# A change to a kernel

A Trainium2 kernel in raw Bass. Each change is traced through the code before it is run; then its result is given, and at the end why.

## The inputs

From the reference program:

~~~python
kernel_name = 'mk_adj_seq_d1_adj_r2_938e06'
~~~

The reference program's inputs, by name, type and shape:

~~~text
x: float32 [4096, 128]
adj: int32 [4096, 4096]
L0_gnn_w_qkv: float32 [128, 384]
L0_gnn_w_proj: float32 [128, 128]
L0_gnn_b_proj: float32 [128]
L0_gnn_w1: float32 [128, 512]
L0_gnn_b1: float32 [512]
L0_gnn_w2: float32 [512, 128]
L0_gnn_b2: float32 [128]
L0_gnn_g1: float32 [128]
L0_gnn_be1: float32 [128]
L0_gnn_g2: float32 [128]
L0_gnn_be2: float32 [128]
~~~

## The kernel

This version passes the check below. Parts that the changes do not touch are left out, as marked.

~~~python
from contextlib import ExitStack
import concourse.bass as bass
from concourse import mybir
ALU = mybir.AluOpType
ACT = mybir.ActivationFunctionType
AX = mybir.AxisListType
F32 = mybir.dt.float32
BF16 = mybir.dt.bfloat16
I32 = mybir.dt.int32
U32 = mybir.dt.uint32
P = 128
BANK = 512
HEADS = 8
# ... lines 14 to 21 stand in the diff
        self.rounds = -(-slots // 8)
        self.cands = 8 * chunks
def graph_layer(nc, x, adj, w_qkv, w_proj, b_proj, w1, b1, w2, b2, g1, be1, g2, be2, out):
    N, D = x.shape
    FF = w1.shape[1]
    HD = D // HEADS
    SCALE = float(HD) ** -0.5
    TILES = N // P
    GROUP = BANK // P
    GROUPS = TILES // GROUP
    CHUNKS = N // BANK
# ... lines 33 to 45 stand in the diff
        if isinstance(s, int):
# ... lines 47 to 50 left out
    with ExitStack() as ctx:
        def sb(name, shape, dt=F32):
            return ctx.enter_context(nc.sbuf_tensor(name, shape, dt))
        def psum(name):
            return ctx.enter_context(nc.psum_tensor(name, [P, BANK], F32))
        def sem(name):
            return ctx.enter_context(nc.semaphore(name))
        w_qkv_sb = sb("w_qkv_sb", [P, 3 * D])
        w_proj_sb = sb("w_proj_sb", [P, D])
# ... lines 60 to 66 stand in the diff
        ones_row = sb("ones_row", [1, P])
        ones_col = sb("ones_col", [P, 1])
        eps_col = sb("eps_col", [P, 1])
        ident = sb("ident", [P, P])
        head_mask = sb("head_mask", [P, HEADS])
        fold_weights = sb("fold_weights", [P, FOLDS, P], BF16)
# ... lines 73 to 80 stand in the diff
        mask_bias = sb("mask_bias", [P, N], BF16)
        scores = sb("scores", [P, N])
# ... lines 83 to 90 stand in the diff
        row_sum = sb("row_sum", [P, 1])
        inv_sum_d = sb("inv_sum_d", [P, 1])
        attn_d = sb("attn_d", [P, D])
# ... lines 94 to 96 left out
        x_grp = [group_buf(scores, b, 1).rearrange("p (t d) -> p t d", t=GROUP) for b in range(2)]
        x_nrm = [group_buf(scores, 2 + b, 1).rearrange("p (t d) -> p t d", t=GROUP) for b in range(2)]
        h_t = [group_buf(scores, 4 + b, 1) for b in range(2)]
        q_stage = [group_buf(scores, 6 + b, 1) for b in range(2)]
        kv_stage = [group_buf(probs_flat, 2 * b, 2).rearrange("p (t d) -> p t d", t=GROUP) for b in range(2)]
        stat6 = [sb(f"stat6_{b}", [P, GROUP, 6]) for b in range(2)]
        mean_var = [sb(f"mean_var{b}", [P, GROUP, 2]) for b in range(2)]
        std = [sb(f"std{b}", [P, GROUP]) for b in range(2)]
        rstd = [sb(f"rstd{b}", [P, GROUP]) for b in range(2)]
        adj_sb = [sb(f"adj_sb{b}", [P, N], I32) for b in range(2)]
        nonzero = sb("nonzero", [P, N], BF16)
# ... lines 108 to 115 stand in the diff
        fold = sb("fold", [P, MAX_SLOTS], I32)
# ... lines 117 to 123 stand in the diff
        dense_needed = sb("dense_needed", [1, 1], I32)
        gathered = [sb(f"gathered{b}", [P, RING_SLOTS[b], 2 * D]) for b in range(2)]
# ... lines 126 to 142 left out
        e_rstd = sb("e_rstd", [P, 1])
# ... lines 144 to 150 stand in the diff
        ps_s, ps_t = ps_d[0:2], ps_d[2:4]
        ps_f, ps_attn, ps_proj, ps_norm = ps_d
        ps_o = psum("ps_o")
# ... lines 154 to 159 stand in the diff
        dve_past = sem("dve_past")
        pool_past = sem("pool_past")
        x_in = [sem("x_in0"), sem("x_in1")]
        p_stat6_made = sem("p_stat6_made")
        p_stats_made = sem("p_stats_made")
        p_std_made = sem("p_std_made")
        p_rstd_made = sem("p_rstd_made")
        p_norm_made = sem("p_norm_made")
        p_norm_turned = sem("p_norm_turned")
        p_h_made = sem("p_h_made")
        p_kv_ready = [sem("p_kv_ready0"), sem("p_kv_ready1")]
        p_kv_kept = [sem("p_kv_kept0"), sem("p_kv_kept1")]
        p_q_ready = sem("p_q_ready")
        p_q_kept = sem("p_q_kept")
        p_keys_ready = sem("p_keys_ready")
        p_keys_kept = sem("p_keys_kept")
        p_values_kept = sem("p_values_kept")
        kv_stored = [sem("kv_stored0"), sem("kv_stored1")]
        q_stored = [sem("q_stored0"), sem("q_stored1")]
        adj_in = [sem("adj_in0"), sem("adj_in1")]
        squares_made = sem("squares_made")
        nonzero_made = sem("nonzero_made")
# ... lines 182 to 207 left out
        d_adj_in = sem("d_adj_in")
        d_q_in = sem("d_q_in")
        d_bias_made = sem("d_bias_made")
        d_q_turned = sem("d_q_turned")
        d_q_kept = sem("d_q_kept")
        d_q_pack = sem("d_q_pack")
# ... lines 214 to 219 left out
        d_turned_kept = [sem("d_turned_kept0"), sem("d_turned_kept1")]
# ... lines 221 to 226 stand in the diff
        bias_ready = sem("bias_ready")
        bias_kept = sem("bias_kept")
# ... lines 229 to 244 left out
        e_y_made = sem("e_y_made")
# ... lines 246 to 253 stand in the diff
        TURNS = TILES // GROUP
# ... lines 255 to 262 left out
        adj_tiles = adj.rearrange("(t p) n -> p t n", p=P)
        adj_rows = adj.rearrange("(t p) n -> p t n", p=HEAVY)
        out_tiles = out.rearrange("(t p) d -> p t d", p=P)
        def one(tiles, t):
            return tiles[:, bass.ds(t, 1), :].rearrange("p a n -> p (a n)")
# ... lines 268 to 279 left out
        def is_early(s, n):
            return isinstance(s, int) and s < n
# ... lines 282 to 291 left out
        def _(sp):
            x_groups = x.rearrange("(g t p) d -> g p t d", t=GROUP, p=P)
            kv_groups = kv_dram.rearrange("(g t p) d -> g p t d", t=GROUP, p=P)
# ... lines 295 to 317 stand in the diff
                    if not last:
                        sp.wait_ge(p_norm_made, g + 1)
                        sp.dma_start(x_grp[b], group(x_groups, g + 2)).then_inc(x_in[b], 16)
                    sp.wait_ge(p_kv_kept[0], g + 1)
                    sp.wait_ge(p_kv_kept[1], g + 1)
                    sp.dma_start(group(kv_groups, g), kv_stage[b]).then_inc(kv_stored[b], 16)
# ... lines 324 to 332 stand in the diff
            sp.dma_start(q_rows_d[:], q_dram[0:P, :]).then_inc(d_q_in, 16)
            for s in range(2):
                sp.dma_start(q_tile[s][:], one(q_tiles, s)).then_inc(q_in[s], 16)
# ... lines 336 to 361 left out
            with sp.If(sp.value_load(dense_needed[0:1, 0:1], min_val=0, max_val=P) > 0):
# ... lines 363 to 377 stand in the diff
            nc.gpsimd.memset(light_rows[:], 1.0).then_inc(const_step, 1)
            nc.gpsimd.memset(fold_weights[:].rearrange("p k q -> p (k q)"), 0.0).then_inc(const_step, 1)
            nc.gpsimd.iota(position_low, [[0, 2], [1, BANK // 2]], base=0, channel_multiplier=0
# ... lines 381 to 393 stand in the diff
                ins = nc.gpsimd.affine_select(out=fold_weights[:, k, :], in_=fold_weights[:, k, :],
                                              compare_op=ALU.not_equal, fill=float(BANK << k), base=0,
                                              pattern=[[-1, P]], channel_multiplier=1)
            ins.then_inc(consts_made, 1)
            nc.gpsimd.tensor_copy(position[:, 0, :], position_low).then_inc(consts_made, 1)
            nc.gpsimd.tensor_copy(position[:, 1, :], position_high).then_inc(consts_made, 1)
            for k in range(FOLDS):
                ins = nc.gpsimd.memset(fold_bit[:, k:k + 1], (BANK << k) + BANK - 1)
            ins.then_inc(consts_made, 1)
# ... lines 403 to 414 stand in the diff
            def project_pair(i):
                for b in range(2):
                    g = 2 * i + b
                    pool.wait_ge(p_kv_kept[0], g + 1)
                    pool.wait_ge(p_kv_kept[1], g + 1)
                    pool.sem_inc(pool_past, 1)
                    nc.gpsimd.tensor_copy(values[:, bass.ds(g * GROUP, GROUP), :], kv_stage[b][:, :, D:2 * D]
                                          ).then_inc(p_values_kept, 1)
# ... lines 423 to 429 left out
            def gather(s, b, r):
# ... lines 431 to 434 left out
                for j in range(kind_of(s).slots):
                    pool.indirect_dma_start(gathered[b][:, j, :], None, kv_dram,
                                            bass.IndirectOffsetOnAxis(ap=index[b][:, j:j + 1], axis=0),
                                            bounds_check=N - 1, oob_is_err=False).then_inc(kv_in[b], 16)
# ... lines 439 to 454 stand in the diff
                            pe.wait_ge(p_kv_kept[half], g)
                        for u in range(HALF):
                            t = half * HALF + u
                            mm = nc.tensor.matmul(ps_t[half][:, u * 2 * D:(u + 1) * 2 * D],
# ... lines 459 to 464 stand in the diff
                        mm = nc.tensor.matmul(ps_o[:, t * P:(t + 1) * P], h_t[b][:, t * P:(t + 1) * P],
                                              w_qkv_sb[:, 0:D], start=True, stop=True)
                    mm.then_inc(p_q_ready, 1)
                    if not (first and b == 0):
# ... lines 469 to 477 stand in the diff
            pe.wait_ge(p_keys_kept, GROUPS)
            def codes(s):
                if is_early(s, 1):
                    pe.wait_ge(bias_kept, 1)
# ... lines 482 to 489 left out
                mm.then_inc(codes_ready, 1)
            def sum_slots(s):
# ... lines 492 to 497 stand in the diff
                                          start=(j == 0), stop=(j == slots - 1))
                mm.then_inc(sum_ready, 1)
# ... lines 500 to 532 left out
            def dense_scores(k, first=False):
                pe.wait_ge(d_q_pack, k + 1)
                for c in range(CHUNKS):
                    if c >= BANKS:
                        pe.wait_ge(d_scores_masked, k * CHUNKS + c - BANKS + 1)
                    nc.tensor.matmul(ps_d[c % BANKS][:], q_pack[:].rearrange("p j r -> p (j r)"),
                                     keys_t[:, c * BANK:(c + 1) * BANK], start=True, stop=True
                                     ).then_inc(d_scores_ready, 1)
            def dense_turn(k):
                pe.wait_ge(d_probs_made, k + 1)
                for j in range(TURNS):
                    if j >= BANKS:
                        pe.wait_ge(d_turned_kept[j % 2], k * (TURNS // 2) + (j - BANKS) // 2 + 1)
                    for u in range(GROUP):
# ... lines 547 to 566 stand in the diff
            dense_scores(0)
# ... lines 568 to 580 stand in the diff
                    sum_slots(s - 1)
# ... lines 582 to 599 left out
            nc.tensor.matmul(ps_e[0:1, 0:1], too_many[:], ones_col[:], start=True, stop=True).then_inc(flag_summed, 1)
            pe.wait_ge(flag_made, 1)
            with pe.If(pe.value_load(dense_needed[0:1, 0:1], min_val=0, max_val=P) > 0):
# ... lines 603 to 651 stand in the diff
                return entries, entries.bitcast(BF16)[:, 0:N // PARTS], nonzero[:, at:at + N // PARTS]
            def square(s, b, r, q):
                if q == 0:
                    act.wait_ge(adj_in[b], 16 * (r + 1))
                entries, squares, _ = part_of(b, q)
                nc.scalar.activation(squares, entries, ACT.Square).then_inc(squares_made, 1)
            def sign(s, b, q):
                act.wait_ge(squares_made, ACT_PARTS * s + q + 1)
                if q == 0 and not is_early(s, 1):
                    act.wait_ge(codes_ready, s)
                _, squares, marks = part_of(b, q)
                nc.scalar.activation(marks, squares, ACT.Sign).then_inc(nonzero_made, 1)
            def square_all(s):
                for q in range(ACT_PARTS):
                    square(s, s % 2, s // 2, q)
# ... lines 667 to 672 stand in the diff
            def tail_std(n):
                act.wait_ge(e_stats_made, n + 1)
                nc.scalar.activation(e_std[:], e_mean_var[:, 1:2], ACT.Sqrt, bias=eps_col[:]).then_inc(e_std_made, 1)
# ... lines 676 to 685 left out
            def dense_exp(k):
                act.wait_ge(d_neg_max, k + 1)
                nc.scalar.activation(scores[:], scores[:], ACT.Exp, bias=neg_max[:], scale=SCALE,
                                     accum_out=row_sum[:]).then_inc(d_probs_made, 1)
            def dense_keep(k):
                for j in range(0, TURNS, 2):
# ... lines 692 to 699 stand in the diff
            dense_exp(0)
            for b in range(2):
                act.wait_ge(kv_stored[b], 16 * (GROUPS // 2))
            act.wait_ge(p_values_kept, GROUPS)
# ... lines 704 to 711 stand in the diff
# ... lines 712 to 736 left out
# ... lines 737 to 749 stand in the diff
                    tail_gelu(TILES + t)
        @block.vector
        def _(dve):
# ... lines 753 to 759 stand in the diff
                dve.wait_ge(x_in[b], 16 * (r + 1))
                for t in range(GROUP):
                    ins = nc.vector.bn_stats(stat6[b][:, t, :], x_grp[b][:, t, :])
                ins.then_inc(p_stat6_made, 1)
                dve.wait_ge(p_stat6_made, g + 1)
                dve.sem_inc(dve_past, 1)
                for t in range(GROUP):
                    ins = nc.vector.bn_aggr(mean_var[b][:, t, :], stat6[b][:, t, :])
                ins.then_inc(p_stats_made, 1)
            def keep(g, b, r, first):
                dve.wait_ge(p_kv_ready[0], g + 1)
                if not first:
                    dve.wait_ge(kv_stored[b], 16 * r)
                    dve.wait_ge(p_values_kept, g - 1)
                nc.vector.tensor_copy(kv_stage[b][:, 0:HALF, :].rearrange("p t d -> p (t d)"), ps_t[0][:]
                                      ).then_inc(p_kv_kept[0], 1)
                dve.wait_ge(p_q_ready, g + 1)
# ... lines 777 to 813 stand in the diff
                if not is_early(s, 1):
# ... lines 815 to 820 stand in the diff
                dve.sem_inc(dve_past, 1)
                for c in range(kind.chunks):
                    nc.vector.max(cand[:, 8 * c:8 * c + 8], ps_c[:, c::kind.chunks]).then_inc(cands_found, 1)
# ... lines 824 to 833 left out
            def note_candidates(s):
# ... lines 835 to 841 left out
                nc.vector.tensor_tensor(worst_cand[:, 0:kind.chunks], worst_cand[:, 0:kind.chunks],
# ... lines 843 to 850 stand in the diff
# ... lines 851 to 935 left out
            def finish_attention(s):
# ... lines 937 to 940 left out
                ins = nc.vector.tensor_tensor(attn[:].rearrange("p (h d) -> p h d", d=HD),
                                              ps_a[:, 0:D].rearrange("p (h d) -> p h d", d=HD),
                                              inv_sum[:].unsqueeze(2).broadcast_to([P, HEADS, HD]), ALU.mult)
# ... lines 944 to 950 stand in the diff
                dve.wait_ge(xt_in, 16 * (n + 1))
                nc.vector.tensor_tensor(x_tile[:], x_tile[:], bias_all[:, 0:D], ALU.add).then_inc(e_x_biased, 1)
# ... lines 953 to 973 left out
            def tail_end(n, b):
                dve.wait_ge(e_x2_biased, n + 1)
                dve.wait_ge(e_ff2_ready, n + 1)
# ... lines 977 to 987 stand in the diff
                    dve.sem_inc(dve_past, 1)
                for c in range(CHUNKS):
                    dve.wait_ge(d_scores_ready, k * CHUNKS + c + 1)
                    dve.sem_inc(dve_past, 1)
                    nc.vector.tensor_tensor_reduce(
                        scores[:, c * BANK:(c + 1) * BANK], ps_d[c % BANKS][:], mask_bias[:, c * BANK:(c + 1) * BANK],
                        1.0, MASKED, ALU.add, ALU.max, chunk_max[:, c:c + 1]).then_inc(d_scores_masked, 1)
                dve.wait_ge(d_scores_masked, (k + 1) * CHUNKS)
                nc.vector.tensor_reduce(row_max[:], chunk_max[:], AX.X, ALU.max).then_inc(d_row_max, 1)
                dve.wait_ge(d_row_max, k + 1)
                nc.vector.tensor_scalar(neg_max[:], row_max[:], -SCALE, None, ALU.mult).then_inc(d_neg_max, 1)
            def dense_keep(k):
                for j in range(1, TURNS, 2):
                    dve.wait_ge(d_probs_turned, k * TURNS + j + 1)
                    nc.vector.tensor_copy(probs_t[:, j * GROUP:(j + 1) * GROUP, :].rearrange("p a b -> p (a b)"),
# ... lines 1003 to 1018 stand in the diff
# ... lines 1019 to 1026 left out
                decode_low(s)
# ... lines 1028 to 1052 stand in the diff
                rounds = kind_of(c).rounds if ahead else 0
# ... lines 1054 to 1117 left out
            nc.vector.tensor_reduce(too_many[:], worst[:], AX.X, ALU.max).then_inc(flag_summed, 1)
            dve.wait_ge(flag_summed, 2)
            nc.vector.tensor_copy(dense_needed[:], ps_e[0:1, 0:1]).then_inc(flag_made, 1)
            dve.wait_ge(flag_made, 1)
# ... lines 1122 to 1135 stand in the diff
def kernel(**inputs):
# ... lines 1137 to 1149 left out
~~~

## The check

Each version is built for the chip and then run in the instruction-level simulator with its race detector on. The run must end, and the outputs must be finite and agree with the reference within bounds. A version can fail by a data race, a semaphore race, a deadlock, NaN or inf, wrong values, a read of memory that it has not written, or a refusal by the build. The simulator fills memory that was never written with NaN and refuses most reads of bytes that still belong to an earlier tile. The race detector takes semaphore waits and drains, with what follows from them, as order. Queue order serves between TensorE's matmuls and transposes, except in the row-tile case below; on another engine it does not order a compute instruction's write after an earlier compute instruction's read, whatever the distance. It also counts as data races, when nothing orders them, two engines on one PSUM bank and 32-partition quadrant, reads included; two matmuls from different row tiles of one tiling mode into one bank and quadrant; and two Pool instructions in which different Q7 cores both read or both write the same 16 partitions, the cores being counted from each operand's start partition. A wait on an engine's compute instruction covers its earlier compute instructions. Most reads of SBUF or PSUM bytes last written under another tensor's name are refused, padding included.

## Change 1, to the kernel above

~~~diff
--- before.py
+++ after.py
@@ -14,8 +14,8 @@
 EPS = 1e-5
 MASKED = -1e30
 FAR = 1 << 20
-HEAVY = 32
-PACK = P // HEAVY
+HEAVY = P // HEADS
+PARTS_OF_TILE = P // HEAVY
 class Kind:
     def __init__(self, chunks, slots):
         self.chunks, self.slots = chunks, slots
@@ -33,13 +33,11 @@
     FB = FF // P
     FOLDS = N // BANK
     assert D == P and FOLDS == 8 and FF == BANK
-    PASSES = HEADS // PACK
-    PACK_D = PACK * HD
     NARROW = Kind(4, 12)
-    EARLY = [Kind(8, 32), Kind(8, 24), Kind(8, 24)] + 4 * [Kind(4, 16)] + [NARROW]
+    EARLY = [Kind(16, 32), Kind(8, 24), Kind(8, 24)] + 4 * [Kind(4, 16)] + [NARROW]
     MAX_SLOTS = max(k.slots for k in EARLY)
     RING_SLOTS = [max(k.slots for k in EARLY[b::2]) for b in range(2)]
-    MAX_CANDS = 64
+    MAX_CANDS = max(k.cands for k in EARLY)
     def kind_of(s):
         return EARLY[s] if isinstance(s, int) and s < len(EARLY) else NARROW
     def gathers_until(s, b, r):
@@ -60,7 +58,6 @@
         w1_sb = sb("w1_sb", [P, FF])
         w2_sb = sb("w2_sb", [P, FB, D])
         norm_cols = sb("norm_cols", [P, 4])
-        bias_rows = sb("bias_rows", [1, 2 * D])
         bias_all = sb("bias_all", [P, 2 * D])
         b1_blocks = sb("b1_blocks", [FB, P])
         block_cols = sb("block_cols", [FB, FB, P])
@@ -73,8 +70,9 @@
         position = sb("position", [1, 2, BANK], BF16)
         ones_bf = sb("ones_bf", [1, P], BF16)
         fold_bit = sb("fold_bit", [P, FOLDS], I32)
-        pack_mask = sb("pack_mask", [P, PACK])
-        pack_rows = sb("pack_rows", [P, HEAVY])
+        pack_mask = sb("pack_mask", [P, HEADS])
+        PLACE = P - HEAVY
+        place = sb("place", [P, PLACE + P])
         light_rows = sb("light_rows", [P, 1])
         keys_t = sb("keys_t", [P, N])
         values = sb("values", [P, TILES, D])
@@ -83,8 +81,8 @@
         probs_t = sb("probs_t", [P, TILES, P])
         q_rows_d = sb("q_rows_d", [P, D])
         q_t = sb("q_t", [P, P])
-        q_pack = sb("q_pack", [P, PACK, HEAVY])
-        packed = sb("packed", [P, PACK, HD])
+        q_pack = sb("q_pack", [P, HEADS, HEAVY])
+        packed = sb("packed", [P, HEADS, HD])
         chunk_max = sb("chunk_max", [P, CHUNKS])
         row_max = sb("row_max", [P, 1])
         neg_max = sb("neg_max", [P, 1])
@@ -108,8 +106,8 @@
         cand = sb("cand", [P, MAX_CANDS])
         cand_int = sb("cand_int", [P, MAX_CANDS], I32)
         spread = sb("spread", [P, MAX_CANDS, FOLDS], I32)
-        spread_rest = [sb(f"spread_rest{r}", [P, MAX_CANDS * FOLDS], I32) for r in range(2)]
-        position_low, position_high = spread_rest[0][0:1, 0:BANK], spread_rest[1][0:1, 0:BANK]
+        spread_rest = sb("spread_rest", [P, MAX_CANDS * FOLDS], I32)
+        position_low, position_high = spread_rest[0:1, 0:BANK], spread_rest[0:1, BANK:2 * BANK]
         found = sb("found", [P, MAX_SLOTS])
         found_int = sb("found_int", [P, MAX_SLOTS], I32)
         low = sb("low", [P, MAX_SLOTS], I32)
@@ -117,7 +115,7 @@
         column = sb("column", [P, MAX_SLOTS])
         slot_bias = [sb(f"slot_bias{b}", [P, MAX_SLOTS]) for b in range(2)]
         index = [sb(f"index{b}", [P, MAX_SLOTS], U32) for b in range(2)]
-        worst_cand = sb("worst_cand", [P, 8])
+        worst_cand = sb("worst_cand", [P, max(k.chunks for k in EARLY)])
         worst_found = sb("worst_found", [P, 1])
         worst = sb("worst", [P, 2])
         too_many = sb("too_many", [P, 1])
@@ -144,7 +142,8 @@
         x2_bias = [sb(f"x2_bias{b}", [P, D]) for b in range(2)]
         x2_norm = sb("x2_norm", [P, D])
         h2_t = sb("h2_t", [P, P])
-        gelu = sb("gelu", [P, FF])
+        gelu = mask_bias[:, 0:2 * FF].bitcast(F32)
+        bias_rows = mask_bias[0:1, 0:4 * D].bitcast(F32)
         y_tile = sb("y_tile", [P, D])
         BANKS = 4
         ps_d = [psum(f"ps_d{b}") for b in range(BANKS)]
@@ -154,6 +153,8 @@
         ps_e = psum("ps_e")
         ps_c = psum("ps_c")
         ps_a = psum("ps_a")
+        w_qkv_in = sem("w_qkv_in")
+        norm_in = sem("norm_in")
         weights_in = sem("weights_in")
         consts_made = sem("consts_made")
         const_step = sem("const_step")
@@ -221,6 +222,7 @@
         d_out_ready = sem("d_out_ready")
         d_inv_sum = sem("d_inv_sum")
         d_packed = sem("d_packed")
+        ident_made = sem("ident_made")
         d_unpacked = sem("d_unpacked")
         d_attn_made = sem("d_attn_made")
         xt_in = sem("xt_in")
@@ -246,8 +248,8 @@
         y_stored = sem("y_stored")
         flag_summed = sem("flag_summed")
         flag_made = sem("flag_made")
-        WEIGHT_LOADS = 4 + 4 + 3
-        CONSTS = 13
+        WEIGHT_LOADS = 3 + 3
+        CONSTS = 12
         PARTS = 4
         ACT_PARTS = 3
         HALF = GROUP // 2
@@ -295,23 +297,20 @@
             q_groups = q_dram.rearrange("(g t p) d -> g p t d", t=GROUP, p=P)
             def group(of, g):
                 return of[bass.ds(g, 1)].rearrange("a p t d -> p (a t) d")
-            for b in range(2):
-                sp.dma_start(x_grp[b], x_groups[b]).then_inc(x_in[b], 16)
-            sp.dma_start(w_qkv_sb[:], w_qkv).then_inc(weights_in, 16)
+            sp.dma_start(x_grp[0], x_groups[0]).then_inc(x_in[0], 16)
+            sp.dma_start(w_qkv_sb[:], w_qkv).then_inc(w_qkv_in, 16)
+            sp.dma_start(x_grp[1], x_groups[1]).then_inc(x_in[1], 16)
             for i, v in enumerate((g1, be1, g2, be2)):
-                sp.dma_start(norm_cols[:, i:i + 1], v.rearrange("(p a) -> p a", a=1)).then_inc(weights_in, 16)
+                sp.dma_start(norm_cols[:, i:i + 1], v.rearrange("(p a) -> p a", a=1)).then_inc(norm_in, 16)
             sp.dma_start(w_proj_sb[:], w_proj).then_inc(weights_in, 16)
             sp.dma_start(w1_sb[:], w1).then_inc(weights_in, 16)
             sp.dma_start(w2_sb[:], w2.rearrange("(b p) d -> p b d", p=P)).then_inc(weights_in, 16)
             sp.dma_start(bias_rows[:, 0:D], b_proj.rearrange("(a d) -> a d", a=1)).then_inc(weights_in, 16)
             sp.dma_start(bias_rows[:, D:2 * D], b2.rearrange("(a d) -> a d", a=1)).then_inc(weights_in, 16)
             sp.dma_start(b1_blocks[:], b1.rearrange("(f p) -> f p", p=P)).then_inc(weights_in, 16)
-            for s in range(2):
-                sp.dma_start(adj_sb[s][:], one(adj_tiles, s)).then_inc(adj_in[s], 16)
             def load_packed(rows):
-                for j in range(PACK):
+                for j in range(HEADS):
                     sp.dma_start(adj_landing[j * HEAVY:(j + 1) * HEAVY, :], rows).then_inc(d_adj_in, 16)
-            load_packed(adj[0:HEAVY, :])
             def project_pair(i, last=False):
                 for b in range(2):
                     g = 2 * i + b
@@ -324,9 +323,13 @@
                     sp.wait_ge(p_q_kept, g + 1)
                     sp.dma_start(group(q_groups, g), q_stage[b].rearrange("p (t d) -> p t d", t=GROUP)
                                  ).then_inc(q_stored[b], 16)
-            with sp.Fori(0, GROUPS // 2 - 1) as i:
+            project_pair(0)
+            sp.dma_start(adj_sb[0][:], one(adj_tiles, 0)).then_inc(adj_in[0], 16)
+            with sp.Fori(1, GROUPS // 2 - 1) as i:
                 project_pair(i)
+            load_packed(adj[0:HEAVY, :])
             project_pair(GROUPS // 2 - 1, True)
+            sp.dma_start(adj_sb[1][:], one(adj_tiles, 1)).then_inc(adj_in[1], 16)
             for b in range(2):
                 sp.wait_ge(q_stored[b], 16 * (GROUPS // 2))
                 sp.wait_ge(kv_stored[b], 16 * (GROUPS // 2))
@@ -363,15 +366,19 @@
                 with sp.Fori(0, TILES) as t:
                     sp.wait_ge(d_q_turned, t + 1)
                     sp.dma_start(q_rows_d[:], one(q_tiles, t)).then_inc(d_q_in, 16)
-                    for i in range(PACK):
-                        sp.wait_ge(d_bias_made, t * PACK + (i + 1))
-                        load_packed(adj_rows[:, bass.ds(t * PACK + i, 1), :].rearrange("p a n -> p (a n)"))
+                    for i in range(PARTS_OF_TILE):
+                        sp.wait_ge(d_bias_made, t * PARTS_OF_TILE + (i + 1))
+                        load_packed(adj_rows[:, bass.ds(t * PARTS_OF_TILE + i, 1), :].rearrange("p a n -> p (a n)"))
                     load_x(TILES + t, t)
                     store(TILES + t, t)
                 sp.wait_ge(y_stored, 16 * 2 * TILES)
         @block.gpsimd
         def _(pool):
             nc.gpsimd.memset(ident[:], 0.0).then_inc(const_step, 1)
+            nc.gpsimd.memset(eps_col[:], EPS).then_inc(ident_made, 1)
+            pool.wait_ge(const_step, 1)
+            nc.gpsimd.affine_select(out=ident[:], in_=ident[:], compare_op=ALU.not_equal, fill=1.0, base=0,
+                                    pattern=[[-1, P]], channel_multiplier=1).then_inc(ident_made, 1)
             nc.gpsimd.memset(head_mask[:], 1.0).then_inc(const_step, 1)
             nc.gpsimd.memset(pack_mask[:], 1.0).then_inc(const_step, 1)
             nc.gpsimd.memset(block_cols[:].rearrange("f c p -> f (c p)"), 0.0).then_inc(const_step, 1)
@@ -381,13 +388,11 @@
                            ).then_inc(const_step, 1)
             nc.gpsimd.iota(position_high, [[BANK // 2, 2], [0, BANK // 2]], base=0, channel_multiplier=0
                            ).then_inc(const_step, 1)
+            nc.gpsimd.memset(place[:], 0.0).then_inc(consts_made, 1)
             nc.gpsimd.memset(ones_row[:], 1.0).then_inc(consts_made, 1)
             nc.gpsimd.memset(ones_col[:], 1.0).then_inc(consts_made, 1)
             nc.gpsimd.memset(ones_bf[:], 1.0).then_inc(consts_made, 1)
-            nc.gpsimd.memset(eps_col[:], EPS).then_inc(consts_made, 1)
             pool.wait_ge(const_step, 8)
-            nc.gpsimd.affine_select(out=ident[:], in_=ident[:], compare_op=ALU.not_equal, fill=1.0, base=0,
-                                    pattern=[[-1, P]], channel_multiplier=1).then_inc(consts_made, 1)
             nc.gpsimd.affine_select(out=block_cols[:], in_=block_cols[:], compare_op=ALU.not_equal, fill=1.0, base=0,
                                     pattern=[[-1, FB], [0, P]], channel_multiplier=1).then_inc(consts_made, 1)
             for k in range(FOLDS):
@@ -403,12 +408,12 @@
             nc.gpsimd.affine_select(out=head_mask[:], in_=head_mask[:], compare_op=ALU.is_ge, fill=0.0, base=0,
                                     pattern=[[-HD, HEADS]], channel_multiplier=1).then_inc(const_step, 1)
             nc.gpsimd.affine_select(out=pack_mask[:], in_=pack_mask[:], compare_op=ALU.is_ge, fill=0.0, base=0,
-                                    pattern=[[-HEAVY, PACK]], channel_multiplier=1).then_inc(const_step, 1)
+                                    pattern=[[-HEAVY, HEADS]], channel_multiplier=1).then_inc(const_step, 1)
             nc.gpsimd.affine_select(out=light_rows[:], in_=light_rows[:], compare_op=ALU.is_ge, fill=0.0, base=-HEAVY,
                                     pattern=[[0, 1]], channel_multiplier=1).then_inc(consts_made, 1)
             pool.wait_ge(const_step, 10)
             nc.gpsimd.affine_select(out=pack_mask[:], in_=pack_mask[:], compare_op=ALU.is_ge, fill=0.0, base=HEAVY - 1,
-                                    pattern=[[HEAVY, PACK]], channel_multiplier=-1).then_inc(consts_made, 1)
+                                    pattern=[[HEAVY, HEADS]], channel_multiplier=-1).then_inc(consts_made, 1)
             nc.gpsimd.affine_select(out=head_mask[:], in_=head_mask[:], compare_op=ALU.is_ge, fill=0.0, base=HD - 1,
                                     pattern=[[HD, HEADS]], channel_multiplier=-1).then_inc(consts_made, 1)
             nc.gpsimd.memset(gathered[0][:].rearrange("p s d -> p (s d)"), 0.0).then_inc(ring_clear, 1)
@@ -439,16 +444,16 @@
             steady(pool, gather)
         @block.tensor
         def _(pe):
-            pe.wait_ge(consts_made, CONSTS)
-            pe.wait_ge(weights_in, 16 * WEIGHT_LOADS)
-            nc.tensor.matmul(ps_c[:, 0:2 * D], ones_row[:], bias_rows[:], start=True, stop=True).then_inc(bias_ready, 1)
-            def project_pair(i, first=False):
+            pe.wait_ge(ident_made, 2)
+            pe.wait_ge(w_qkv_in, 16)
+            def turn_group(g, b):
+                pe.wait_ge(p_norm_made, g + 1)
+                for t in range(GROUP):
+                    mm = nc.tensor.transpose(ps_s[b][:, t * P:(t + 1) * P], x_nrm[b][:, t, :], ident[:])
+                mm.then_inc(p_norm_turned, 1)
+            def project_pair(i, first=False, last=False):
                 for b in range(2):
                     g = 2 * i + b
-                    pe.wait_ge(p_norm_made, g + 1)
-                    for t in range(GROUP):
-                        mm = nc.tensor.transpose(ps_s[b][:, t * P:(t + 1) * P], x_nrm[b][:, t, :], ident[:])
-                    mm.then_inc(p_norm_turned, 1)
                     pe.wait_ge(p_h_made, g + 1)
                     for half in range(2):
                         if not (first and b == 0):
@@ -459,6 +464,8 @@
                                                   h_t[b][:, t * P:(t + 1) * P], w_qkv_sb[:, D:3 * D],
                                                   start=True, stop=True)
                         mm.then_inc(p_kv_ready[half], 1)
+                        if half == 0 and not (last and b == 1):
+                            turn_group(g + 1, 1 - b)
                     if not (first and b == 0):
                         pe.wait_ge(p_q_kept, g)
                     for t in range(GROUP):
@@ -469,9 +476,14 @@
                         pe.wait_ge(p_keys_kept, g)
                     nc.tensor.matmul(ps_e[:], w_qkv_sb[:, D:2 * D], h_t[b], start=True, stop=True
                                      ).then_inc(p_keys_ready, 1)
-            project_pair(0, True)
-            with pe.Fori(1, GROUPS // 2) as i:
+            turn_group(0, 0)
+            project_pair(0, first=True)
+            pe.wait_ge(consts_made, CONSTS)
+            pe.wait_ge(weights_in, 16 * WEIGHT_LOADS)
+            nc.tensor.matmul(ps_c[:, 0:2 * D], ones_row[:], bias_rows, start=True, stop=True).then_inc(bias_ready, 1)
+            with pe.Fori(1, GROUPS // 2 - 1) as i:
                 project_pair(i)
+            project_pair(GROUPS // 2 - 1, last=True)
             for half in range(2):
                 pe.wait_ge(p_kv_kept[half], GROUPS)
             pe.wait_ge(p_q_kept, GROUPS)
@@ -492,6 +504,8 @@
                 pe.wait_ge(weighted_made, s + 1)
                 if not is_early(s, 1):
                     pe.wait_ge(attn_made, s)
+                else:
+                    pe.wait_ge(d_attn_made, 1)
                 slots = kind_of(s).slots
                 for j in range(slots):
                     mm = nc.tensor.matmul(ps_a[:, 0:D], ident[:], prod[:, j, :],
@@ -547,20 +561,19 @@
                         c = j * GROUP + u
                         mm = nc.tensor.transpose(ps_d[j % BANKS][:, u * P:(u + 1) * P], scores[:, c * P:(c + 1) * P], ident[:])
                     mm.then_inc(d_probs_turned, 1)
-            def dense_values(k, p):
+            def dense_values(k):
                 for j in range(2):
                     pe.wait_ge(d_turned_kept[j], (k + 1) * (TURNS // 2))
                 if not is_early(k, 1):
-                    pe.wait_ge(d_attn_made, k)
+                    pe.wait_ge(d_packed, k)
                 for c in range(TILES):
-                    mm = nc.tensor.matmul(ps_o[:, 0:PACK_D], probs_t[:, c, :],
-                                          values[:, c, p * PACK_D:(p + 1) * PACK_D],
+                    mm = nc.tensor.matmul(ps_o[:, 0:D], probs_t[:, c, :], values[:, c, :],
                                           start=(c == 0), stop=(c == TILES - 1))
                 mm.then_inc(d_out_ready, 1)
-            def dense_unpack(k, p):
+            def dense_unpack(k, i, last):
                 pe.wait_ge(d_packed, k + 1)
-                nc.tensor.matmul(ps_o[0:HEAVY, 2 * P + p * PACK_D:2 * P + (p + 1) * PACK_D], pack_rows[:],
-                                 packed[:].rearrange("p j d -> p (j d)"), start=True, stop=True
+                nc.tensor.matmul(ps_a[:, 0:D], place[:, PLACE - i * HEAVY:PLACE - i * HEAVY + P],
+                                 packed[:].rearrange("p h d -> p (h d)"), start=(i == 0), stop=last
                                  ).then_inc(d_unpacked, 1)
             codes(0)
             dense_begin(0)
@@ -568,13 +581,10 @@
             codes(1)
             dense_turn(0)
             pe.wait_ge(p_values_kept, GROUPS)
-            dense_values(0, 0)
+            pe.wait_ge(consts_made, CONSTS + 1)
+            dense_values(0)
+            dense_unpack(0, 0, True)
             codes(2)
-            dense_unpack(0, 0)
-            dense_scores(1)
-            dense_turn(1)
-            dense_values(1, 1)
-            dense_unpack(1, 1)
             def step(s, b, r):
                 tail = not is_early(s, 1)
                 if tail:
@@ -603,49 +613,27 @@
                 with pe.Fori(0, TILES) as t:
                     pe.wait_ge(e_y_made, t + TILES)
                     dense_begin(t + 1)
-                    for i in range(PACK):
-                        for p in range(PASSES):
-                            k = t * PACK * PASSES + ((i + 1) * PASSES + p)
-                            dense_scores(k)
-                            dense_turn(k)
-                            dense_values(k, p)
-                            dense_unpack(k, p)
-                    pe.wait_ge(d_attn_made, (t * PACK + (PACK + 1)) * PASSES)
+                    for i in range(PARTS_OF_TILE):
+                        k = t * PARTS_OF_TILE + (i + 1)
+                        dense_scores(k)
+                        dense_turn(k)
+                        dense_values(k)
+                        dense_unpack(k, i, i == PARTS_OF_TILE - 1)
+                    pe.wait_ge(d_attn_made, t + 2)
                     tail_turn(TILES + t, attn_d)
                     tail_project(TILES + t)
                     tail_feed(TILES + t)
                     tail_out(TILES + t)
         @block.scalar
         def _(act):
-            act.wait_ge(consts_made, CONSTS)
-            act.wait_ge(weights_in, 16 * WEIGHT_LOADS)
+            act.wait_ge(ident_made, 2)
             def deviation(g, b):
                 act.wait_ge(p_stats_made, g + 1)
                 nc.scalar.activation(std[b][:], mean_var[b][:, :, 1], ACT.Sqrt, bias=eps_col[:]).then_inc(p_std_made, 1)
-            def project_pair(i, last=False):
-                for b in range(2):
-                    g = 2 * i + b
-                    act.wait_ge(p_norm_turned, g + 1)
-                    nc.scalar.activation(h_t[b], ps_s[b][:], ACT.Identity, bias=norm_cols[:, 1:2],
-                                         scale=norm_cols[:, 0:1]).then_inc(p_h_made, 1)
-                    act.wait_ge(p_kv_ready[1], g + 1)
-                    if not (isinstance(i, int) and i == 0):
-                        act.wait_ge(kv_stored[b], 16 * i)
-                        act.wait_ge(p_values_kept, g - 1)
-                    nc.scalar.copy(kv_stage[b][:, HALF:, :].rearrange("p t d -> p (t d)"), ps_t[1][:]
-                                   ).then_inc(p_kv_kept[1], 1)
-                    act.wait_ge(p_keys_ready, g + 1)
-                    nc.scalar.copy(keys_t[:, bass.ds(g * BANK, BANK)], ps_e[:]).then_inc(p_keys_kept, 1)
-                    if not last:
-                        deviation(g + 2, b)
-            act.wait_ge(bias_ready, 1)
-            nc.scalar.copy(bias_all[:], ps_c[:, 0:2 * D]).then_inc(bias_kept, 1)
-            deviation(0, 0)
-            deviation(1, 1)
-            project_pair(0)
-            with act.Fori(1, GROUPS // 2 - 1) as i:
-                project_pair(i)
-            project_pair(GROUPS // 2 - 1, True)
+            def scale_group(g, b):
+                act.wait_ge(p_norm_turned, g + 1)
+                nc.scalar.activation(h_t[b], ps_s[b][:], ACT.Identity, bias=norm_cols[:, 1:2],
+                                     scale=norm_cols[:, 0:1]).then_inc(p_h_made, 1)
             def part_of(b, q):
                 at = q * (N // PARTS)
                 entries = adj_sb[b][:, at:at + N // PARTS]
@@ -667,6 +655,37 @@
             def sign_all(s):
                 for q in range(ACT_PARTS):
                     sign(s, s % 2, q)
+            def project_pair(i, last=False):
+                for b in range(2):
+                    g = 2 * i + b
+                    if not (last and b == 1):
+                        scale_group(g + 1, 1 - b)
+                    if not last:
+                        deviation(g + 2, b)
+                    else:
+                        square(0, 0, 0, b)
+                    act.wait_ge(p_kv_ready[1], g + 1)
+                    if not (isinstance(i, int) and i == 0):
+                        act.wait_ge(kv_stored[b], 16 * i)
+                        act.wait_ge(p_values_kept, g - 1)
+                    nc.scalar.copy(kv_stage[b][:, HALF:, :].rearrange("p t d -> p (t d)"), ps_t[1][:]
+                                   ).then_inc(p_kv_kept[1], 1)
+                    if last:
+                        if b == 0:
+                            square(0, 0, 0, 2)
+                        sign(0, 0, b)
+                    act.wait_ge(p_keys_ready, g + 1)
+                    nc.scalar.copy(keys_t[:, bass.ds(g * BANK, BANK)], ps_e[:]).then_inc(p_keys_kept, 1)
+            deviation(0, 0)
+            deviation(1, 1)
+            act.wait_ge(norm_in, 16 * 4)
+            scale_group(0, 0)
+            project_pair(0)
+            act.wait_ge(bias_ready, 1)
+            nc.scalar.copy(bias_all[:], ps_c[:, 0:2 * D]).then_inc(bias_kept, 1)
+            with act.Fori(1, GROUPS // 2 - 1) as i:
+                project_pair(i)
+            project_pair(GROUPS // 2 - 1, True)
             def tail_turned(n):
                 act.wait_ge(e_attn_turned, n + 1)
                 nc.scalar.copy(attn_t[:], ps_attn[:, 0:P]).then_inc(e_attn_t_kept, 1)
@@ -692,8 +711,7 @@
                     act.wait_ge(d_probs_turned, k * TURNS + j + 1)
                     nc.scalar.copy(probs_t[:, j * GROUP:(j + 1) * GROUP, :].rearrange("p a b -> p (a b)"),
                                    ps_d[j % BANKS][:]).then_inc(d_turned_kept[0], 1)
-            square_all(0)
-            sign_all(0)
+            sign(0, 0, 2)
             dense_begin(0)
             square_all(1)
             sign_all(1)
@@ -704,8 +722,6 @@
             dense_keep(0)
             square_all(2)
             sign_all(2)
-            dense_exp(1)
-            dense_keep(1)
             square_all(3)
             def step(s, b, r):
                 tail = not is_early(s, 1)
@@ -737,13 +753,12 @@
             act.wait_ge(flag_made, 1)
             with act.If(act.value_load(dense_needed[0:1, 0:1], min_val=0, max_val=P) > 0):
                 with act.Fori(0, TILES) as t:
-                    act.wait_ge(d_q_pack, (t * PACK + 1) * PASSES)
+                    act.wait_ge(d_q_pack, t * PARTS_OF_TILE + 1)
                     dense_begin(t + 1)
-                    for i in range(PACK):
-                        for p in range(PASSES):
-                            k = t * PACK * PASSES + ((i + 1) * PASSES + p)
-                            dense_exp(k)
-                            dense_keep(k)
+                    for i in range(PARTS_OF_TILE):
+                        k = t * PARTS_OF_TILE + (i + 1)
+                        dense_exp(k)
+                        dense_keep(k)
                     tail_turned(TILES + t)
                     tail_std(TILES + t)
                     tail_h2(TILES + t)
@@ -753,7 +768,9 @@
             nc.vector.memset(worst_cand[:], 0.0).then_inc(worst_step, 1)
             nc.vector.memset(worst_found[:], 0.0).then_inc(worst_step, 1)
             def dense_mask(n):
-                dve.wait_ge(d_adj_in, 16 * PACK * (n + 1))
+                if is_early(n, 1):
+                    dve.wait_ge(bias_ready, 1)
+                dve.wait_ge(d_adj_in, 16 * HEADS * (n + 1))
                 nc.vector.tensor_scalar(mask_bias[:], adj_landing, 0.0, MASKED, ALU.is_equal, ALU.mult
                                         ).then_inc(d_bias_made, 1)
             def statistics(g, b, r):
@@ -777,37 +794,6 @@
                 if not first:
                     dve.wait_ge(q_stored[b], 16 * r)
                 nc.vector.tensor_copy(q_stage[b], ps_o[:]).then_inc(p_q_kept, 1)
-            def project_pair(i, last=False):
-                first = isinstance(i, int) and i == 0
-                for b in range(2):
-                    g = 2 * i + b
-                    dve.wait_ge(p_std_made, g + 1)
-                    nc.vector.reciprocal(rstd[b][:], std[b][:]).then_inc(p_rstd_made, 1)
-                    dve.wait_ge(p_rstd_made, g + 1)
-                    if not first:
-                        dve.wait_ge(p_norm_turned, g - 1)
-                    for t in range(GROUP):
-                        ins = nc.vector.tensor_scalar(x_nrm[b][:, t, :], x_grp[b][:, t, :], mean_var[b][:, t, 0:1],
-                                                      rstd[b][:, t:t + 1], ALU.subtract, ALU.mult)
-                    ins.then_inc(p_norm_made, 1)
-                    if b == 1:
-                        keep(g - 1, 0, i, first)
-                    elif not first:
-                        keep(g - 1, 1, i - 1, isinstance(i, int) and i == 1)
-                    if not last:
-                        statistics(g + 2, b, i + 1)
-            statistics(0, 0, 0)
-            statistics(1, 1, 0)
-            dve.wait_ge(consts_made, CONSTS)
-            nc.vector.tensor_reduce(pack_rows[:], ident[:].rearrange("p (j r) -> p r j", j=PACK), AX.X, ALU.add
-                                    ).then_inc(consts_made, 1)
-            project_pair(0)
-            project_pair(1)
-            dense_mask(0)
-            with dve.Fori(2, GROUPS // 2 - 1) as i:
-                project_pair(i)
-            project_pair(GROUPS // 2 - 1, True)
-            keep(GROUPS - 1, 1, GROUPS // 2 - 1, False)
             def mark(s, b, r):
                 cols = slice(ACT_PARTS * (N // PARTS), N)
                 dve.wait_ge(adj_in[b], 16 * (r + 1))
@@ -815,6 +801,39 @@
                     dve.wait_ge(codes_ready, s)
                 nc.vector.tensor_scalar(nonzero[:, cols], adj_sb[b][:, cols], 0.0, None, ALU.not_equal
                                         ).then_inc(nonzero_made, 1)
+            def normalise(g, b, first=False):
+                dve.wait_ge(p_std_made, g + 1)
+                nc.vector.reciprocal(rstd[b][:], std[b][:]).then_inc(p_rstd_made, 1)
+                dve.wait_ge(p_rstd_made, g + 1)
+                if not first:
+                    dve.wait_ge(p_norm_turned, g - 1)
+                for t in range(GROUP):
+                    ins = nc.vector.tensor_scalar(x_nrm[b][:, t, :], x_grp[b][:, t, :], mean_var[b][:, t, 0:1],
+                                                  rstd[b][:, t:t + 1], ALU.subtract, ALU.mult)
+                ins.then_inc(p_norm_made, 1)
+            def project_pair(i, last=False):
+                first = isinstance(i, int) and i == 0
+                for b in range(2):
+                    g = 2 * i + b
+                    if not (last and b == 1):
+                        normalise(g + 1, 1 - b, first and b == 0)
+                    if not last:
+                        statistics(g + 2, b, i + 1)
+                    elif b == 0:
+                        mark(0, 0, 0)
+                    else:
+                        dense_mask(0)
+                    keep(g, b, i, first)
+            statistics(0, 0, 0)
+            statistics(1, 1, 0)
+            normalise(0, 0, True)
+            project_pair(0)
+            dve.wait_ge(consts_made, CONSTS)
+            nc.vector.tensor_reduce(place[:, PLACE:P], ident[:].rearrange("p (h r) -> p r h", h=HEADS), AX.X, ALU.add
+                                    ).then_inc(consts_made, 1)
+            with dve.Fori(1, GROUPS // 2 - 1) as i:
+                project_pair(i)
+            project_pair(GROUPS // 2 - 1, True)
             def candidates(s):
                 kind = kind_of(s)
                 dve.wait_ge(codes_ready, s + 1)
@@ -843,8 +862,8 @@
                                         cand[:, 7:kind.cands:8], ALU.max).then_inc(worst_step, 1)
             def sources(kind):
                 flat = spread[:, 0:kind.cands, :].rearrange("p a b -> p (a b)")
-                rest = [r[:, 0:kind.cands * FOLDS] for r in spread_rest]
-                return [flat, rest[0], rest[1], rest[0]]
+                rest = spread_rest[:, 0:kind.cands * FOLDS]
+                return [flat, rest, flat, rest]
             def find_round(s, r):
                 kind = kind_of(s)
                 if r == 0:
@@ -944,7 +963,7 @@
                 if is_early(s, 1):
                     ins.then_inc(light_attn_made, 1)
                     dve.wait_ge(light_attn_made, 1)
-                    dve.wait_ge(d_attn_made, PASSES)
+                    dve.wait_ge(d_attn_made, 1)
                     ins = nc.vector.tensor_copy(attn[0:HEAVY, :], attn_d[0:HEAVY, :])
                 ins.then_inc(attn_made, 1)
             def tail_x(n):
@@ -977,11 +996,11 @@
                 if not is_early(n, 1):
                     dve.wait_ge(y_stored, 16 * n)
                 nc.vector.tensor_tensor(y_tile[:], ps_e[:, 0:D], x2_bias[b][:], ALU.add).then_inc(e_y_made, 1)
-            def dense_scores(k, p, i, first=False):
+            def dense_scores(k, i, first=False):
                 if not first:
                     dve.wait_ge(d_scores_ready, k * CHUNKS)
-                nc.vector.tensor_tensor(q_pack[:], q_t[:, i * HEAVY:(i + 1) * HEAVY].unsqueeze(1).broadcast_to([P, PACK, HEAVY]),
-                                        head_mask[:, p * PACK:(p + 1) * PACK].unsqueeze(2).broadcast_to([P, PACK, HEAVY]),
+                nc.vector.tensor_tensor(q_pack[:], q_t[:, i * HEAVY:(i + 1) * HEAVY].unsqueeze(1).broadcast_to([P, HEADS, HEAVY]),
+                                        head_mask[:].unsqueeze(2).broadcast_to([P, HEADS, HEAVY]),
                                         ALU.mult).then_inc(d_q_pack, 1)
                 if not first:
                     dve.wait_ge(d_probs_turned, k * TURNS)
@@ -1003,16 +1022,17 @@
                                           ps_d[j % BANKS][:]).then_inc(d_turned_kept[1], 1)
                 dve.wait_ge(d_probs_made, k + 1)
                 nc.vector.reciprocal(inv_sum_d[:], row_sum[:]).then_inc(d_inv_sum, 1)
-            def dense_finish(k, p, i):
+            def dense_pack(k):
                 dve.wait_ge(d_inv_sum, k + 1)
                 dve.wait_ge(d_out_ready, k + 1)
-                nc.vector.scalar_tensor_tensor(packed[:], ps_o[:, 0:PACK_D].rearrange("p (j d) -> p j d", d=HD),
-                                               inv_sum_d[:], pack_mask[:].unsqueeze(2).broadcast_to([P, PACK, HD]),
+                if not is_early(k, 1):
+                    dve.wait_ge(d_unpacked, k)
+                nc.vector.scalar_tensor_tensor(packed[:], ps_o[:, 0:D].rearrange("p (h d) -> p h d", d=HD),
+                                               inv_sum_d[:], pack_mask[:].unsqueeze(2).broadcast_to([P, HEADS, HD]),
                                                ALU.mult, ALU.mult).then_inc(d_packed, 1)
+            def dense_finish(k):
                 dve.wait_ge(d_unpacked, k + 1)
-                nc.vector.tensor_copy(attn_d[i * HEAVY:(i + 1) * HEAVY, p * PACK_D:(p + 1) * PACK_D],
-                                      ps_o[0:HEAVY, 2 * P + p * PACK_D:2 * P + (p + 1) * PACK_D]
-                                      ).then_inc(d_attn_made, 1)
+                nc.vector.tensor_copy(attn_d[:], ps_a[:, 0:D]).then_inc(d_attn_made, 1)
             def search(s, b):
                 candidates(s)
                 candidates_int(s)
@@ -1028,25 +1048,22 @@
                 decode_column(s)
                 decode_index(s, b)
                 note_found(s)
-            dve.wait_ge(bias_kept, 1)
-            mark(0, 0, 0)
             search(0, 0)
             mark(1, 1, 0)
             for b in range(2):
                 dve.wait_ge(q_stored[b], 16 * (GROUPS // 2))
             dve.wait_ge(d_bias_made, 1)
             dve.wait_ge(d_q_kept, 1)
-            dense_scores(0, 0, 0, True)
+            dense_scores(0, 0, True)
             search(1, 1)
             mark(2, 0, 1)
             for b in range(2):
                 dve.wait_ge(kv_stored[b], 16 * (GROUPS // 2))
             dve.wait_ge(p_values_kept, GROUPS)
             dense_keep(0)
-            dense_finish(0, 0, 0)
-            dense_scores(1, 1, 0)
-            dense_keep(1)
-            dense_finish(1, 1, 0)
+            dense_pack(0)
+            dense_finish(0)
+            dve.wait_ge(bias_kept, 1)
             def step(s, b, r):
                 ahead = there(s, SEEK)
                 c = s + SEEK
@@ -1122,14 +1139,14 @@
             with dve.If(dve.value_load(dense_needed[0:1, 0:1], min_val=0, max_val=P) > 0):
                 with dve.Fori(0, TILES) as t:
                     dve.wait_ge(d_q_kept, t + 2)
-                    for i in range(PACK):
-                        dense_mask(t * PACK + (i + 1))
-                        dve.wait_ge(d_bias_made, t * PACK + (i + 2))
-                        for p in range(PASSES):
-                            k = t * PACK * PASSES + ((i + 1) * PASSES + p)
-                            dense_scores(k, p, i)
-                            dense_keep(k)
-                            dense_finish(k, p, i)
+                    for i in range(PARTS_OF_TILE):
+                        k = t * PARTS_OF_TILE + (i + 1)
+                        dense_mask(k)
+                        dve.wait_ge(d_bias_made, t * PARTS_OF_TILE + (i + 2))
+                        dense_scores(k, i)
+                        dense_keep(k)
+                        dense_pack(k)
+                    dense_finish(t * PARTS_OF_TILE + PARTS_OF_TILE)
                     whole_tail(TILES + t, 0)
 NAMES = ["x", "adj"] + [f"L0_gnn_{n}" for n in
                         ("w_qkv", "w_proj", "b_proj", "w1", "b1", "w2", "b2", "g1", "be1", "g2", "be2")]
~~~

### Trace

1. The diff in order.
- Constants: HEAVY 32 to 16, PARTS_OF_TILE 8; first kind (16, 32); MAX_CANDS 128.
- SBUF: `pack_rows` becomes `place` [128, 240]; one `spread_rest`; wider `worst_cand`; `gelu` and `bias_rows` become views of `mask_bias`.
- Semaphores: `w_qkv_in`, `norm_in`, `ident_made`; WEIGHT_LOADS 6, CONSTS 12.
- SP: loads reordered; adj loads moved behind projection pairs.
- Pool: `ident` made first, `place` cleared.
- PE: `turn_group` runs one group ahead; bias matmul after pair 0; the dense result is unpacked into `ps_a`.
- ACT: `scale_group` runs ahead; tile 0's squares and signs move into the last projection pair.
- DVE: `normalise` runs ahead; `mark` and `dense_mask` move into the last pair; `dense_pack` and `dense_finish` are split.

2. Constant counts. `consts_made` on Pool: place, ones_row, ones_col, ones_bf (4), block_cols (5), fold_weights (6), position twice (8), fold_bit (9), light_rows, pack_mask, head_mask (12). CONSTS is 12. `const_step` has eight increments before the wait for 8, and the earlier wait for 1 can only follow the `ident` memset. `ident_made` reaches 2 with `eps_col` and `ident`. DMAs: one `w_qkv_in`, four `norm_in`, six `weights_in`. All agree.

3. Shapes. Does `spread_rest[0:1, BANK:2 * BANK]` fit? MAX_CANDS * FOLDS is 128 * 8 = 1024 words, exactly 2 * 512. With 16 chunks each `ps_c[:, c::16]` has 32 elements, and `cand[:, 7:128:8]` gives 16, the width of `worst_cand`. The visible SBUF changes net to about 0.6 KiB, and a total cannot be formed from the printed allocations.

4. `place`. DVE waits for `consts_made` 12, which covers Pool's memset, then writes columns 112 to 127 with p % 16 one-hot. For i the slice starts at 112 - 16i, so output row m = 16i + p % 16. At i = 7 it spans 0:128. PE waits for 13 before the first use. The indices and the order hold.

5. `mask_bias` views. Could `dense_mask(0)` overwrite `bias_rows` before PE reads them? `dve.wait_ge(bias_ready, 1)` stands ahead of it, and the matmul increments `bias_ready`. `gelu` for tile 0 follows an attention result that DVE makes after its dense mask reads. In the fallback, `dense_mask` follows a tail that waits `e_ff2_ready`. These views are of the same tensor.

6. `ps_a`. `dense_unpack(0, 0, True)` writes it first; DVE copies it to `attn_d` and increments `d_attn_made`; `sum_slots(0)` now waits for `d_attn_made` 1. In the fallback eight matmuls accumulate, `dense_finish(8t + 8)` waits for `d_unpacked` 8t + 9, and PE waits for `d_attn_made` t + 2 before the next group. `packed` is guarded by `d_unpacked` k, and `ps_o` by `d_packed` k.

7. Projection, first trips. DVE normalises groups 0 and 1; PE turns 0; ACT scales 0. PE's group 0 half 0 is followed by turn 1, then half 1, q and keys. ACT scales 1 and makes deviation 2, which needs `p_stats_made` 3; DVE issues statistics 2 before `keep(0)`. Does `scale_group(2, 0)` overwrite `h_t[0]` too early? It waits for `p_norm_turned` 3, and that turn sits in PE's group 1, behind every group 0 matmul. `statistics(2, 0, 1)` waits for the reload of `x_grp[0]`, which SP issues after `p_norm_made` 1, so `mean_var[0]` is free. In a middle pair (i = 2, groups 4 and 5) the same pattern gives turns 5 and 6. In the last pair group 6 turns 7 and group 7 turns nothing: eight turns. No cycle appears.

8. ACT's last pair, i = 3. With b = 0 the `else` branch runs `square(0, 0, 0, 0)`; after the kv copy come `square(0, 0, 0, 2)` and `sign(0, 0, 0)`. With b = 1 come `square(0, 0, 0, 1)`, the kv copy and `sign(0, 0, 1)`. After the pair `sign(0, 0, 2)` follows. So `squares_made` becomes 1 by part 0, 2 by part 2, and 3 by part 1.

9. Does the wait in `sign` still name the square it reads? The line is `act.wait_ge(squares_made, ACT_PARTS * s + q + 1)`.
- For q = 0 it waits for 1: part 0, right.
- For q = 1 it waits for 2: met by parts 0 and 2, while part 1 is increment 3.
- For q = 2 it waits for 3, which covers everything.
The middle one is wrong: `sign(0, 0, 1)` reads the part 1 `squares` that `square(0, 0, 0, 1)` writes, and its semaphore wait is satisfied before that square has finished.

10. Could another wait order them? Between the two stand `p_kv_ready[1]` 8, `kv_stored[1]` 48 and `p_values_kept` 6, then the kv copy. PE's group 7 half 1 needs `p_h_made` 8 and `p_kv_kept[1]` 7, both signalled by ACT instructions issued before this square. `kv_stored` 48 concerns stores of earlier pairs, and `p_values_kept` 6 concerns Pool copies of groups up to 5. None depends on the square. The kv copy's own increment is not waited for by ACT before the sign. Only ACT queue order remains, with one copy between. The Trainium skill's VectorE page says that a same-engine read-after-write is not made safe by the pipeline drain, though one intervening op removed staleness in its measurement; for ScalarE queue distance nothing comparable is printed. The check counts semaphore waits and drains as order, so the pair stands unordered.

11. Other places. `mark(0, 0, 0)` touches columns 3072 onward, apart from ACT's three parts. `sources` now reuses `flat`; its round waits are in left-out lines and decide nothing here.

12. Weighing. Projection, bias views and dense unpacking close on printed waits. The square of part 1 against the sign of part 1 is a write followed by a read on ACT whose wait counts the wrong increment, and it lies on the unconditional path. The forecast is a data race on part 1 of `adj_sb0`; the one doubt is whether the intervening copy is accepted as enough distance.

Verdict before the run: it fails with a data race (chance of passing: 20 in 100).

### Result

The version failed with a data race.

~~~text
RaceCondition: Single-core race (core 0)
READ(adj_sb0) without proper synchronization with prior op WRITE(adj_sb0) which is Activation instruction #35, but this READ is only synchronized with Activation instructions through #32.
Prior Instruction I-3476 : ACT Activation out=[dt.bfloat16@adj_sb0_set+2048:[[8192, 128], [1, 1024]]] in=[dt.int32@adj_sb0_set+1024:[[4096, 128], [1, 1024]], 0, 1, 0] func=ActivationFunctionType.Square  update:S[squares_made]++1
Current Instruction I-3482 : ACT Activation wait:S[squares_made]>=2 out=[dt.bfloat16@nonzero_set+1024:[[4096, 128], [1, 1024]]] in=[dt.bfloat16@adj_sb0_set+2048:[[8192, 128], [1, 1024]], 0, 1, 0] func=ActivationFunctionType.Sign  update:S[nonzero_made]++1
~~~

## Trying a fix

Steps 8 and 9 found this fault. Instruction I-3482, the part 1 `Sign`, waits for `squares_made` >= 2, but I-3476, the part 1 `Square`, is the third increment. Making part 1 second and part 2 third restores the count's meaning for every `sign`.

~~~diff
--- before.py
+++ after.py
@@ -664,5 +664,5 @@
                         deviation(g + 2, b)
                     else:
-                        square(0, 0, 0, b)
+                        square(0, 0, 0, 2 * b)
                     act.wait_ge(p_kv_ready[1], g + 1)
                     if not (isinstance(i, int) and i == 0):
@@ -673,5 +673,5 @@
                     if last:
                         if b == 0:
-                            square(0, 0, 0, 2)
+                            square(0, 0, 0, 1)
                         sign(0, 0, b)
                     act.wait_ge(p_keys_ready, g + 1)
~~~

The squares now run in the order 0, 1, 2, so the waits for 1, 2 and 3 name the parts that the signs read. The three `squares_made` increments stay three, no space is added, and the parts are disjoint, so no new cycle arises. The remaining risk is a second fault hidden behind this one, likely around the moved loads into `adj_landing` or the round waits on the reused `spread`, which rest on left-out lines. A pass is more likely than not. Chance of passing: 77 in 100.

The patched version passed the check.

The run confirms that issuing the parts as 0, 1, 2 clears the race, and that no second fault shows behind it; the patched version was not run on a chip. The patch cures the fault. It adds no wait and keeps all three squares inside the last projection pair, so nothing is given up. With the squares of tile 0 left in the order 0, 2, 1, a wait for 3 before `sign(0, 0, 1)` would also cover the square of part 1; that was not run, and the same count for later tiles would rest on left-out lines. The forecast's risks around `adj_landing` and the `spread` rounds were guesses at left-out lines.

## Why change 1 failed

The rule comes from the code: `sign` waits by count, `ACT_PARTS * s + q + 1`, so a tile's squares have to be issued in the order of `q`. Before the change `square_all(0)` ran its loop over `q` ahead of `sign_all(0)`, which kept that order.

Harm on a chip is not run and unclear. The Trainium skill's VectorE page measured a ScalarE accumulator output read stale as the next op's `scale` operand, and found one intervening DVE op enough. A stale read here would take raw int32 bytes as bf16 squares.

The trace in hindsight. The cause was reached. Step 9 decided it, on the issue order set out in step 8, and both hold, as does step 10's finding that no other wait covers the square.

The result settles step 12's doubt: the checker does not accept the copy between as order. Step 1 is too broad where it says that tile 0's signs move into the last projection pair: the third, `sign(0, 0, 2)`, stands after it, as step 8 says. Step 11 left the `sources` reuse to left-out lines, and the patched version, with the same lines there, ran clean. The trace named no second fault, and the run showed none.

To carry over. When work counted by one semaphore is reordered or split among other instructions, list the new issue order of the increments and check that each count-based wait still covers the instruction whose output it guards, for instance by its own increment or, for a compute instruction, by that of a later compute instruction of the same engine. This holds on the same engine too.
